# A change to a kernel

A Trainium2 kernel in raw Bass. Each change is traced through the code before it is run; then its result is given, and at the end why.

## The reference

~~~python
import numpy as np
import jax
import jax.numpy as jnp
def _softmax(x, axis=-1):
    return jax.nn.softmax(x, axis=axis)
def _gelu(x):
    return jax.nn.gelu(x, approximate=True)
def _silu(x):
    return jax.nn.silu(x)
def _sigmoid(x):
    return jax.nn.sigmoid(x)
def _layernorm(x, axis=-1, eps=1e-05):
    m = jnp.mean(x, axis=axis, keepdims=True)
    v = jnp.var(x, axis=axis, keepdims=True)
    return (x - m) / jnp.sqrt(v + eps)
def _scatter_add(tgt, idx, src, axis=0):
    return tgt.at[idx].add(src)
def _segment_sum(src, seg, n):
    return jax.ops.segment_sum(src, seg, n)
kernel_name = 'mk_rec_standalone_d1_rec_r8_c248be'
def setup_inputs(seed: int=0):
    np.random.seed(seed)
    _w = jnp.asarray
    def _rec_inputs():
        import jax
        import jax.numpy as jnp
        _rk = jax.random.key(seed)
        r_feature = -0.0002422 + 0.999987 * jax.random.normal(jax.random.fold_in(_rk, 1), (512, 200, 64), jnp.float32)
        return r_feature
    r_feature = _rec_inputs()
    def _L0_rec_setup():
        import jax, jax.numpy as jnp
        import numpy as np
        B, F, E = (256, 200, 64)
        key = jax.random.key(seed)
        k1, k2 = jax.random.split(key)
        feature = jax.random.normal(k1, (B, F, E), dtype=jnp.float32)
        weight = 0.01 * jax.random.normal(k2, (F, E, E), dtype=jnp.float32)
        return {'feature': feature, 'weight': weight}
    _L0_rec_all = _L0_rec_setup()
    _L0_rec_in = {k: v for k, v in _L0_rec_all.items() if k in ('weight',)}
    del _L0_rec_all
    return {'r_feature': r_feature, 'L0_rec_weight': _L0_rec_in['weight']}
def reference(r_feature, L0_rec_weight):
    import jax
    import jax.numpy as jnp
    def _L0_rec_ref(feature, weight):
        import jax, jax.numpy as jnp
        import numpy as np
        B, F, E = (256, 200, 64)
        bilinear = jnp.einsum('bie,ied->bid', feature, weight)
        out = jnp.einsum('bid,bjd->bij', bilinear, feature)
        return out
    y = _L0_rec_ref(r_feature, L0_rec_weight)
    return y
_drawn_inputs = setup_inputs
def setup_inputs(seed=0):
    import zlib
    import numpy as np
    out = dict(_drawn_inputs(seed))
    spreads = {}
    factors = {}
    for name, (base, spread) in spreads.items():
        noise = np.random.default_rng([zlib.crc32(name.encode()), seed]).standard_normal(out[name].shape)
        drawn = base * np.exp(spread * noise) if base else spread * noise
        out[name] = jnp.asarray(drawn.astype(out[name].dtype))
    for name, factor in factors.items():
        out[name] = (out[name] * factor).astype(out[name].dtype)
    return out
~~~

## The kernel

This version passes the check below.

~~~python
import concourse.bass as bass
from concourse import mybir
F32 = mybir.dt.float32
BATCH, FIELDS, EMB = 512, 200, 64
GROUPS = 4
HALVES = 2
QUADS = BATCH // GROUPS // 4
SLOTS_PER_HALF = 2 * QUADS
TOP, MID, TAIL = 128, 64, 8
TAIL_TILE = 32
LOW_ROWS, TOP_ROWS = range(TOP, FIELDS), range(0, TOP)
BANK = 512
BANK_PAIRS = 4
BANK_FIELDS = BANK // SLOTS_PER_HALF
MIX_UNIT = 2 * BANK_FIELDS
MIX_UNITS = {"low": -(-len(LOW_ROWS) // MIX_UNIT), "top": len(TOP_ROWS) // MIX_UNIT}
UNITS = {"mid": QUADS // 2, "tail": QUADS // 4, "top": QUADS}
SLOTS = 4
ROUNDS = {part: units // 2 // SLOTS for part, units in UNITS.items()}
DMAS = {"mid": 1, "tail": 4, "top": 1}
PARTS = ("mid", "tail", "top")
MIXES = sum(MIX_UNITS.values())
SCORES = sum(UNITS.values())
ENGINE_SCORES = SCORES // 2
SLOT_OUTS = 16 * sum(ROUNDS[p] * DMAS[p] for p in PARTS)
FREE = 1
W_PIECES = ((TOP, FIELDS), (0, TOP))
X_PIECES = 8
PIECE_QUADS = QUADS // X_PIECES
X_LOADS = 16 * X_PIECES
def scores_before(part):
    return sum(UNITS[p] for p in PARTS[:PARTS.index(part)])
def outs_before(part):
    return 16 * sum(ROUNDS[p] * DMAS[p] for p in PARTS[:PARTS.index(part)])
def mix_units(chunk):
    rows = LOW_ROWS if chunk == "low" else TOP_ROWS
    for u in range(MIX_UNITS[chunk]):
        first = rows[0] + u * MIX_UNIT
        yield u, first, min(MIX_UNIT, rows[-1] + 1 - first)
def engine_mixes(chunk, engine, before=None):
    units = MIX_UNITS[chunk] if before is None else before
    return sum(u % 2 == engine for u in range(units))
def group_mixes(engine):
    return engine_mixes("low", engine) + engine_mixes("top", engine)
def half_rows(h):
    return slice(h * EMB, (h + 1) * EMB)
def build(nc, x, weight, out_top, out_mid, out_tail):
    sb = lambda name, shape: nc.alloc_sbuf_tensor(name, shape, F32)
    w_sb = sb("w_sb", [128, FIELDS, EMB])
    x_sb = sb("x_sb", [128, 2, QUADS, FIELDS, 2])
    mixed = sb("mixed", [128, QUADS, TOP, 2])
    tile = sb("tile", [128, SLOTS, 2, HALVES, 2, FIELDS])
    psum = nc.alloc_psum_tensor("psum", [128, 2 * BANK_PAIRS, BANK], F32)
    sem = nc.alloc_semaphore
    w_loaded = [sem(f"w_loaded{n}") for n in range(len(W_PIECES))]
    x_loaded = sem("x_loaded")
    mix_ready = sem("mix_ready")
    score_ready = sem("score_ready")
    mix_copied = [sem("mix_act"), sem("mix_dve")]
    score_copied = [sem("score_act"), sem("score_dve")]
    slot_out = [sem(f"slot_out{s}") for s in range(SLOTS)]
    with nc.Block() as block:
        @block.sync
        def _(sp):
            def load_x(g, piece):
                a = piece * PIECE_QUADS
                sp.dma_start(x_sb[:, g % 2, a:a + PIECE_QUADS], x[g, :, a:a + PIECE_QUADS]).then_inc(x_loaded, 16)
            def load_w(n):
                a, b = W_PIECES[n]
                sp.dma_start(w_sb[:, a:b, :], weight[:, a:b, :]).then_inc(w_loaded[n], 16)
            def write_tile(g, part, t):
                s = t % SLOTS
                done = FREE + g * ENGINE_SCORES + scores_before(part) // 2 + t + 1
                sp.wait_ge(score_copied[0], done)
                sp.wait_ge(score_copied[1], done)
                if part == "tail":
                    for c in range(4):
                        last = TAIL_TILE * (c + 1)
                        sp.dma_start(out_tail[g, t, c], tile[last - TAIL:last, s]).then_inc(slot_out[s], 16)
                else:
                    out = out_top if part == "top" else out_mid
                    sp.dma_start(out[g, t], tile[:, s]).then_inc(slot_out[s], 16)
            for piece in range(X_PIECES):
                load_x(0, piece)
            for n in range(len(W_PIECES)):
                load_w(n)
            for g in range(GROUPS):
                written = 0
                for part in PARTS:
                    for t in range(UNITS[part] // 2):
                        write_tile(g, part, t)
                        written += 1
                        if written % 3 == 0 and written // 3 <= X_PIECES and g + 1 < GROUPS:
                            load_x(g + 1, written // 3 - 1)
            for s in range(SLOTS):
                sp.wait_ge(slot_out[s], GROUPS * SLOT_OUTS)
        @block.tensor
        def _(pe):
            def mix(g, buf, chunk):
                pe.wait_ge(w_loaded[0 if chunk == "low" else 1], 16)
                for u, first, fields in mix_units(chunk):
                    if u < BANK_PAIRS:
                        before = g * ENGINE_SCORES + (0 if chunk == "low" else scores_before("top") // 2)
                        pe.wait_ge(score_copied[u % 2], FREE + before)
                    else:
                        engine = u % 2
                        before = engine_mixes("low", engine) if chunk == "top" else 0
                        before += engine_mixes(chunk, engine, u - BANK_PAIRS + 1)
                        pe.wait_ge(mix_copied[engine], g * group_mixes(engine) + before)
                    for n in range(fields):
                        bank, r = u % BANK_PAIRS * 2 + n // BANK_FIELDS, n % BANK_FIELDS
                        for h in range(HALVES):
                            last = nc.tensor.matmul(
                                psum[half_rows(h), bank, r * SLOTS_PER_HALF:(r + 1) * SLOTS_PER_HALF],
                                w_sb[half_rows(h), first + n, :], x_sb[half_rows(h), buf, :, first + n, :],
                                start=True, stop=True)
                    last.then_inc(mix_ready, 1)
            def score(g, buf, part, matmuls):
                chunk = "top" if part == "top" else "low"
                for engine in range(2):
                    done = engine_mixes("low", engine) + (engine_mixes("top", engine) if chunk == "top" else 0)
                    pe.wait_ge(mix_copied[engine], g * group_mixes(engine) + done)
                for u in range(UNITS[part]):
                    if part == "tail" or u >= BANK_PAIRS:
                        done = (scores_before(part) + u - BANK_PAIRS) // 2 + 1
                        pe.wait_ge(score_copied[u % 2], FREE + g * ENGINE_SCORES + done)
                    for partition, piece, rows, quad, pair in matmuls(u):
                        for h in range(HALVES):
                            last = nc.tensor.matmul(
                                psum[partition:partition + len(rows), u % BANK_PAIRS * 2 + h,
                                     piece * FIELDS:(piece + 1) * FIELDS],
                                mixed[half_rows(h), quad, rows[0]:rows[-1] + 1, pair],
                                x_sb[half_rows(h), buf, quad, :, pair],
                                start=True, stop=True)
                    last.then_inc(score_ready, 1)
            def mid_matmuls(u):
                return [(pair * MID, a, range(MID), 2 * u + a, pair) for a in range(2) for pair in range(2)]
            def tail_matmuls(u):
                rows = range(MID + TAIL - TAIL_TILE, MID + TAIL)
                return [((2 * q + pair) * TAIL_TILE, a, rows, 4 * u + 2 * a + q, pair)
                        for a in range(2) for q in range(2) for pair in range(2)]
            def top_matmuls(u):
                return [(0, pair, range(TOP), u, pair) for pair in range(2)]
            for g in range(GROUPS):
                buf = g % 2
                pe.wait_ge(x_loaded, (g + 1) * X_LOADS)
                mix(g, buf, "low")
                score(g, buf, "mid", mid_matmuls)
                score(g, buf, "tail", tail_matmuls)
                mix(g, buf, "top")
                score(g, buf, "top", top_matmuls)
        def copies(eng, copy, engine):
            def copy_mix(g, chunk):
                for u, first, fields in mix_units(chunk):
                    if u % 2 != engine:
                        continue
                    ready = g * MIXES + (MIX_UNITS["low"] if chunk == "top" else 0) + u + 1
                    eng.wait_ge(mix_ready, ready)
                    bank = u % BANK_PAIRS * 2
                    i = first - (TOP if chunk == "low" else 0)
                    source = psum[:, bank:bank + 2, :].rearrange(
                        "p b (r q s) -> p q (b r) s", r=BANK_FIELDS, q=QUADS)
                    copy(mixed[:, :, i:i + fields, :], source[:, :, 0:fields, :]).then_inc(mix_copied[engine], 1)
            def copy_scores(g, part, k, slots_used=True):
                for s in range(SLOTS):
                    u = 2 * s + engine
                    ready = g * SCORES + scores_before(part) + k * (2 * SLOTS) + u + 1
                    eng.wait_ge(score_ready, ready)
                    if slots_used:
                        out = g * SLOT_OUTS + outs_before(part) + k * (16 * DMAS[part])
                        eng.wait_ge(slot_out[s], out)
                    bank = u % BANK_PAIRS * 2
                    copy(tile[:, s, engine].rearrange("p h a j -> p h (a j)"),
                         psum[:, bank:bank + 2, 0:2 * FIELDS]).then_inc(score_copied[engine], 1)
            def copy_rounds(g, part, first=0):
                with eng.Fori(first, ROUNDS[part]) as k:
                    copy_scores(g, part, k)
            def copy_rest(g):
                copy_scores(g, "tail", 0)
                copy_mix(g, "top")
                copy_rounds(g, "top")
            eng.sem_inc(score_copied[engine], FREE)
            copy_mix(0, "low")
            copy_scores(0, "mid", 0, slots_used=False)
            copy_rounds(0, "mid", first=1)
            copy_rest(0)
            with eng.Fori(1, GROUPS) as g:
                copy_mix(g, "low")
                copy_rounds(g, "mid")
                copy_rest(g)
        @block.scalar
        def _(act):
            copies(act, nc.scalar.copy, 0)
        @block.vector
        def _(dve):
            copies(dve, nc.vector.tensor_copy, 1)
def kernel(r_feature, L0_rec_weight):
    import numpy as np
    import concourse.bacc as bacc
    from concourse.bass_utils import run_bass_kernel_spmd
    x = np.asarray(r_feature).reshape(GROUPS, HALVES, QUADS, 2, FIELDS, EMB)
    x = np.ascontiguousarray(x.transpose(0, 1, 5, 2, 4, 3)).reshape(GROUPS, HALVES * EMB, QUADS, FIELDS, 2)
    w = np.asarray(L0_rec_weight).transpose(1, 0, 2)
    w = np.ascontiguousarray(np.concatenate([w, w], axis=0))
    nc = bacc.Bacc("TRN2", target_bir_lowering=False, num_devices=1)
    shapes = {
        "top": (GROUPS, QUADS // 2, TOP, 2, HALVES, 2, FIELDS),
        "mid": (GROUPS, QUADS // 4, 2 * MID, 2, HALVES, 2, FIELDS),
        "tail": (GROUPS, QUADS // 8, 4, TAIL, 2, HALVES, 2, FIELDS),
    }
    args = [nc.dram_tensor("x_dram", x.shape, F32, kind="ExternalInput").ap(),
            nc.dram_tensor("w_dram", w.shape, F32, kind="ExternalInput").ap()]
    args += [nc.dram_tensor(f"out_{n}_dram", s, F32, kind="ExternalOutput").ap() for n, s in
             ((n, shapes[n]) for n in ("top", "mid", "tail"))]
    build(nc, *args)
    r = run_bass_kernel_spmd(nc, [{"x_dram": x, "w_dram": w}], core_ids=[0]).results[0]
    top = r["out_top_dram"].transpose(0, 4, 1, 3, 5, 2, 6).reshape(GROUPS, HALVES, QUADS, 2, TOP, FIELDS)
    mid = r["out_mid_dram"].reshape(GROUPS, QUADS // 4, 2, MID, 2, HALVES, 2, FIELDS)
    mid = mid.transpose(0, 5, 1, 4, 6, 2, 3, 7).reshape(GROUPS, HALVES, QUADS, 2, MID, FIELDS)
    tail = r["out_tail_dram"].reshape(GROUPS, QUADS // 8, 2, 2, TAIL, 2, HALVES, 2, FIELDS)
    tail = tail.transpose(0, 6, 1, 5, 7, 2, 3, 4, 8).reshape(GROUPS, HALVES, QUADS, 2, TAIL, FIELDS)
    return np.concatenate([top, mid, tail], axis=4).reshape(BATCH, FIELDS, FIELDS)
~~~

## The check

Each version is built for the chip and then run in the instruction-level simulator with its race detector on. The run must end, and the outputs must be finite and agree with the reference within bounds. A version can fail by a data race, a semaphore race, a deadlock, NaN or inf, wrong values, a read of memory that it has not written, or a refusal by the build. The simulator fills memory that was never written with NaN and refuses most reads of bytes that still belong to an earlier tile. The race detector takes semaphore waits and drains, with what follows from them, as order. Queue order serves between TensorE's matmuls and transposes, except in the row-tile case below; on another engine it does not order a compute instruction's write after an earlier compute instruction's read, whatever the distance. It also counts as data races, when nothing orders them, two engines on one PSUM bank and 32-partition quadrant, reads included; two matmuls from different row tiles of one tiling mode into one bank and quadrant; and two Pool instructions in which different Q7 cores both read or both write the same 16 partitions, the cores being counted from each operand's start partition. A wait on an engine's compute instruction covers its earlier compute instructions. Most reads of SBUF or PSUM bytes last written under another tensor's name are refused, padding included.

## Change 1, to the kernel above

~~~diff
--- before.py
+++ after.py
@@ -2,192 +2,243 @@
 from concourse import mybir
 F32 = mybir.dt.float32
 BATCH, FIELDS, EMB = 512, 200, 64
-GROUPS = 4
-HALVES = 2
-QUADS = BATCH // GROUPS // 4
-SLOTS_PER_HALF = 2 * QUADS
-TOP, MID, TAIL = 128, 64, 8
-TAIL_TILE = 32
-LOW_ROWS, TOP_ROWS = range(TOP, FIELDS), range(0, TOP)
+GROUPS, SLOTS = 8, 64
+MAIN, REST = 96, 8
+TOP = MAIN + REST
+PIECES = 3
+PIECE = MAIN // PIECES
+MIX = [(16 * m, 8, 2) for m in range(5)] + [(80, 4, 2), (88, 4, 2), (MAIN, 4, 1)]
+MIXES = len(MIX)
+MADE = FIELDS // 2
 BANK = 512
 BANK_PAIRS = 4
-BANK_FIELDS = BANK // SLOTS_PER_HALF
-MIX_UNIT = 2 * BANK_FIELDS
-MIX_UNITS = {"low": -(-len(LOW_ROWS) // MIX_UNIT), "top": len(TOP_ROWS) // MIX_UNIT}
-UNITS = {"mid": QUADS // 2, "tail": QUADS // 4, "top": QUADS}
-SLOTS = 4
-ROUNDS = {part: units // 2 // SLOTS for part, units in UNITS.items()}
-DMAS = {"mid": 1, "tail": 4, "top": 1}
-PARTS = ("mid", "tail", "top")
-MIXES = sum(MIX_UNITS.values())
-SCORES = sum(UNITS.values())
-ENGINE_SCORES = SCORES // 2
-SLOT_OUTS = 16 * sum(ROUNDS[p] * DMAS[p] for p in PARTS)
-FREE = 1
-W_PIECES = ((TOP, FIELDS), (0, TOP))
-X_PIECES = 8
-PIECE_QUADS = QUADS // X_PIECES
-X_LOADS = 16 * X_PIECES
-def scores_before(part):
-    return sum(UNITS[p] for p in PARTS[:PARTS.index(part)])
-def outs_before(part):
-    return 16 * sum(ROUNDS[p] * DMAS[p] for p in PARTS[:PARTS.index(part)])
-def mix_units(chunk):
-    rows = LOW_ROWS if chunk == "low" else TOP_ROWS
-    for u in range(MIX_UNITS[chunk]):
-        first = rows[0] + u * MIX_UNIT
-        yield u, first, min(MIX_UNIT, rows[-1] + 1 - first)
-def engine_mixes(chunk, engine, before=None):
-    units = MIX_UNITS[chunk] if before is None else before
-    return sum(u % 2 == engine for u in range(units))
-def group_mixes(engine):
-    return engine_mixes("low", engine) + engine_mixes("top", engine)
+UNIT_SAMPLES = 2
+SCORES = SLOTS // UNIT_SAMPLES
+MIX_AFTER = (7, 9, 12, 14, 17, 20, 22, 24)
+UNITS = SCORES + MIXES
+STEPS = 8
+STEP_SLOTS = SLOTS // STEPS
+STEP_UNITS = STEP_SLOTS // UNIT_SAMPLES
+NEXT_STEPS_AFTER = {28: 0, 30: 1}
+STEPS_AFTER = {STEP_UNITS * n + 2: n + 2 for n in range(STEPS - 2)}
+EXPANSIONS = 3
+TILE_UNITS = 2
+TILES = SCORES // TILE_UNITS
+TILE_SLOTS = 4
 def half_rows(h):
     return slice(h * EMB, (h + 1) * EMB)
-def build(nc, x, weight, out_top, out_mid, out_tail):
+def position(m):
+    return sum(width * banks for _, width, banks in MIX[:m])
+def engine_of(u):
+    return 0 if u % 2 == 0 or u % 8 == 7 else 1
+def fields_by_position():
+    made = [[], []]
+    for first, width, banks in MIX:
+        if first == MAIN:
+            for h in range(2):
+                made[h] += range(first + h * width, first + (h + 1) * width)
+        else:
+            for bank in range(banks):
+                for h in range(2):
+                    a = h * TOP + first + bank * width
+                    made[h ^ bank] += range(a, a + width)
+    return [made[h] + made[1 - h] for h in range(2)]
+def order(g):
+    for u in range(SCORES):
+        yield "score", g, u
+        if u in MIX_AFTER and g + 1 < GROUPS:
+            yield "mix", g + 1, MIX_AFTER.index(u)
+def count_copies():
+    copies, number = [], {}
+    units = [("mix", 0, m) for m in range(MIXES)] + [unit for g in range(GROUPS) for unit in order(g)]
+    a = d = 0
+    for n, (kind, g, k) in enumerate(units):
+        engine = 0 if kind == "mix" else engine_of(k)
+        a, d = a + (engine == 0), d + (engine == 1)
+        copies.append((a, d))
+        number[kind, g, k] = n
+    return copies, number
+COPIES, NUMBER = count_copies()
+STRIDE = [COPIES[MIXES - 1 + UNITS][e] - COPIES[MIXES - 1][e] for e in range(2)]
+def build(nc, x, x_rest, weight, weight_rest, out, out_rest):
     sb = lambda name, shape: nc.alloc_sbuf_tensor(name, shape, F32)
-    w_sb = sb("w_sb", [128, FIELDS, EMB])
-    x_sb = sb("x_sb", [128, 2, QUADS, FIELDS, 2])
-    mixed = sb("mixed", [128, QUADS, TOP, 2])
-    tile = sb("tile", [128, SLOTS, 2, HALVES, 2, FIELDS])
+    w_sb = sb("w_sb", [128, TOP, EMB])
+    x_in = sb("x_in", [128, TOP, SLOTS])
+    x_now = sb("x_now", [128, SLOTS, TOP])
+    made = sb("made", [128, 2, SLOTS, MADE])
+    mixed = sb("mixed", [128, SLOTS, FIELDS])
+    tile = sb("tile", [128, TILE_SLOTS, 2, TILE_UNITS, UNIT_SAMPLES * FIELDS])
     psum = nc.alloc_psum_tensor("psum", [128, 2 * BANK_PAIRS, BANK], F32)
     sem = nc.alloc_semaphore
-    w_loaded = [sem(f"w_loaded{n}") for n in range(len(W_PIECES))]
-    x_loaded = sem("x_loaded")
-    mix_ready = sem("mix_ready")
-    score_ready = sem("score_ready")
-    mix_copied = [sem("mix_act"), sem("mix_dve")]
-    score_copied = [sem("score_act"), sem("score_dve")]
-    slot_out = [sem(f"slot_out{s}") for s in range(SLOTS)]
+    zeroed = sem("zeroed")
+    w_loaded = [sem(f"w_loaded{p}") for p in range(PIECES + 1)]
+    x_loaded = [sem(f"x_loaded{p}") for p in range(PIECES + 1)]
+    x_placed = sem("x_placed")
+    mixed_placed = sem("mixed_placed")
+    unit_ready = sem("unit_ready")
+    copied = [sem("copied_act"), sem("copied_dve")]
+    slot_out = [sem(f"slot_out{s}") for s in range(TILE_SLOTS)]
+    def piece_of(m):
+        return MIX[m][0] // PIECE
     with nc.Block() as block:
         @block.sync
         def _(sp):
-            def load_x(g, piece):
-                a = piece * PIECE_QUADS
-                sp.dma_start(x_sb[:, g % 2, a:a + PIECE_QUADS], x[g, :, a:a + PIECE_QUADS]).then_inc(x_loaded, 16)
-            def load_w(n):
-                a, b = W_PIECES[n]
-                sp.dma_start(w_sb[:, a:b, :], weight[:, a:b, :]).then_inc(w_loaded[n], 16)
-            def write_tile(g, part, t):
-                s = t % SLOTS
-                done = FREE + g * ENGINE_SCORES + scores_before(part) // 2 + t + 1
-                sp.wait_ge(score_copied[0], done)
-                sp.wait_ge(score_copied[1], done)
-                if part == "tail":
-                    for c in range(4):
-                        last = TAIL_TILE * (c + 1)
-                        sp.dma_start(out_tail[g, t, c], tile[last - TAIL:last, s]).then_inc(slot_out[s], 16)
+            def load_x(g, p):
+                if p < PIECES:
+                    fields = slice(p * PIECE, (p + 1) * PIECE)
+                    sp.dma_start(x_in[:, fields, :], x[g, :, fields, :]).then_inc(x_loaded[p], 16)
                 else:
-                    out = out_top if part == "top" else out_mid
-                    sp.dma_start(out[g, t], tile[:, s]).then_inc(slot_out[s], 16)
-            for piece in range(X_PIECES):
-                load_x(0, piece)
-            for n in range(len(W_PIECES)):
-                load_w(n)
+                    sp.dma_start(x_in[half_rows(0), MAIN:TOP, :], x_rest[g]).then_inc(x_loaded[p], 16)
+            def load_w(p):
+                if p < PIECES:
+                    fields = slice(p * PIECE, (p + 1) * PIECE)
+                    sp.dma_start(w_sb[:, fields, :], weight[:, fields, :]).then_inc(w_loaded[p], 16)
+                else:
+                    sp.dma_start(w_sb[half_rows(0), MAIN:TOP, :], weight_rest[:]).then_inc(w_loaded[p], 16)
+            for p in range(PIECES + 1):
+                load_x(0, p)
+                load_w(p)
             for g in range(GROUPS):
-                written = 0
-                for part in PARTS:
-                    for t in range(UNITS[part] // 2):
-                        write_tile(g, part, t)
-                        written += 1
-                        if written % 3 == 0 and written // 3 <= X_PIECES and g + 1 < GROUPS:
-                            load_x(g + 1, written // 3 - 1)
-            for s in range(SLOTS):
-                sp.wait_ge(slot_out[s], GROUPS * SLOT_OUTS)
+                for t in range(TILES):
+                    k = g * TILES + t
+                    s = k % TILE_SLOTS
+                    for u in range(TILE_UNITS * t, TILE_UNITS * (t + 1)):
+                        e = engine_of(u)
+                        sp.wait_ge(copied[e], COPIES[NUMBER["score", g, u]][e])
+                    sp.dma_start(out[g, t], tile[0:MAIN, s]).then_inc(slot_out[s], 16)
+                    sp.dma_start(out_rest[g, t], tile[MAIN:TOP, s, 0]).then_inc(slot_out[s], 16)
+                    if g + 1 < GROUPS and t == (5 if g == 0 else 0):
+                        sp.wait_ge(x_placed, STEPS * (g + 1))
+                        sp.wait_ge(unit_ready, NUMBER["mix", g, MIXES - 1] + 1)
+                        for p in range(PIECES + 1):
+                            load_x(g + 1, p)
+            for s in range(TILE_SLOTS):
+                sp.wait_ge(slot_out[s], 32 * (GROUPS * TILES // TILE_SLOTS))
+        @block.gpsimd
+        def _(pool):
+            nc.gpsimd.memset(x_in[half_rows(1), MAIN:TOP, :], 0.0).then_inc(zeroed, 1)
+            pool.wait_ge(zeroed, 1)
+            for g in range(GROUPS):
+                for p in range(PIECES + 1):
+                    pool.wait_ge(x_loaded[p], 16 * (g + 1))
+                for c in range(STEPS):
+                    if g > 0:
+                        pool.wait_ge(unit_ready, NUMBER["score", g - 1, (c + 1) * STEP_UNITS - 1] + 1)
+                    slots = slice(c * STEP_SLOTS, (c + 1) * STEP_SLOTS)
+                    nc.gpsimd.tensor_copy(
+                        x_now[:, slots, :], x_in[:, :, slots].rearrange("p f s -> p s f")).then_inc(x_placed, 1)
         @block.tensor
         def _(pe):
-            def mix(g, buf, chunk):
-                pe.wait_ge(w_loaded[0 if chunk == "low" else 1], 16)
-                for u, first, fields in mix_units(chunk):
-                    if u < BANK_PAIRS:
-                        before = g * ENGINE_SCORES + (0 if chunk == "low" else scores_before("top") // 2)
-                        pe.wait_ge(score_copied[u % 2], FREE + before)
+            def wait_banks(n, g=None):
+                old = n - BANK_PAIRS
+                for e in range(2):
+                    if old >= 0 and (old == 0 or COPIES[old][e] > COPIES[old - 1][e]):
+                        if g is None:
+                            pe.wait_ge(copied[e], COPIES[old][e])
+                        else:
+                            pe.wait_ge(copied[e], g * STRIDE[e] + (COPIES[old][e] - STRIDE[e]))
+            def mix(n, m):
+                first, width, banks = MIX[m]
+                bank = n % BANK_PAIRS * 2
+                for r in range(width):
+                    for swap in range(2):
+                        for h in range(1 if first == MAIN else 2):
+                            field = first + swap * width + r
+                            last = nc.tensor.matmul(
+                                psum[half_rows(h ^ swap), bank + (swap if banks == 2 else 0),
+                                     r * SLOTS:(r + 1) * SLOTS],
+                                w_sb[half_rows(h), field, :], x_in[half_rows(h), field, :],
+                                start=True, stop=True)
+                last.then_inc(unit_ready, 1)
+            def score(n, u):
+                bank = n % BANK_PAIRS * 2
+                for a in range(UNIT_SAMPLES):
+                    slot = UNIT_SAMPLES * u + a
+                    for h, rows in enumerate((TOP, MAIN)):
+                        last = nc.tensor.matmul(
+                            psum[0:rows, bank + h, a * FIELDS:(a + 1) * FIELDS],
+                            x_now[half_rows(h), slot, 0:rows], mixed[half_rows(h), slot, :], start=True, stop=True)
+                last.then_inc(unit_ready, 1)
+            def wait_constant():
+                pe.wait_ge(w_loaded[0], 16)
+            def wait_step(g, u):
+                if u % STEP_UNITS == 0:
+                    steps = u // STEP_UNITS + 1
+                    pe.wait_ge(x_placed, g * STEPS + steps)
+                    pe.wait_ge(mixed_placed, g * (EXPANSIONS * STEPS) + EXPANSIONS * steps)
+            for m in range(MIXES):
+                n = NUMBER["mix", 0, m]
+                wait_banks(n)
+                pe.wait_ge(x_loaded[piece_of(m)], 16)
+                pe.wait_ge(w_loaded[piece_of(m)], 16)
+                mix(n, m)
+            with pe.Fori(0, GROUPS - 1) as g:
+                for kind, to, k in order(1):
+                    n = NUMBER[kind, to, k]
+                    wait_banks(n, g)
+                    if kind == "mix":
+                        if k == 0 or piece_of(k) != piece_of(k - 1):
+                            pe.wait_ge(x_loaded[piece_of(k)], 16 * g + 32)
+                        wait_constant()
+                        mix(n, k)
                     else:
-                        engine = u % 2
-                        before = engine_mixes("low", engine) if chunk == "top" else 0
-                        before += engine_mixes(chunk, engine, u - BANK_PAIRS + 1)
-                        pe.wait_ge(mix_copied[engine], g * group_mixes(engine) + before)
-                    for n in range(fields):
-                        bank, r = u % BANK_PAIRS * 2 + n // BANK_FIELDS, n % BANK_FIELDS
-                        for h in range(HALVES):
-                            last = nc.tensor.matmul(
-                                psum[half_rows(h), bank, r * SLOTS_PER_HALF:(r + 1) * SLOTS_PER_HALF],
-                                w_sb[half_rows(h), first + n, :], x_sb[half_rows(h), buf, :, first + n, :],
-                                start=True, stop=True)
-                    last.then_inc(mix_ready, 1)
-            def score(g, buf, part, matmuls):
-                chunk = "top" if part == "top" else "low"
-                for engine in range(2):
-                    done = engine_mixes("low", engine) + (engine_mixes("top", engine) if chunk == "top" else 0)
-                    pe.wait_ge(mix_copied[engine], g * group_mixes(engine) + done)
-                for u in range(UNITS[part]):
-                    if part == "tail" or u >= BANK_PAIRS:
-                        done = (scores_before(part) + u - BANK_PAIRS) // 2 + 1
-                        pe.wait_ge(score_copied[u % 2], FREE + g * ENGINE_SCORES + done)
-                    for partition, piece, rows, quad, pair in matmuls(u):
-                        for h in range(HALVES):
-                            last = nc.tensor.matmul(
-                                psum[partition:partition + len(rows), u % BANK_PAIRS * 2 + h,
-                                     piece * FIELDS:(piece + 1) * FIELDS],
-                                mixed[half_rows(h), quad, rows[0]:rows[-1] + 1, pair],
-                                x_sb[half_rows(h), buf, quad, :, pair],
-                                start=True, stop=True)
-                    last.then_inc(score_ready, 1)
-            def mid_matmuls(u):
-                return [(pair * MID, a, range(MID), 2 * u + a, pair) for a in range(2) for pair in range(2)]
-            def tail_matmuls(u):
-                rows = range(MID + TAIL - TAIL_TILE, MID + TAIL)
-                return [((2 * q + pair) * TAIL_TILE, a, rows, 4 * u + 2 * a + q, pair)
-                        for a in range(2) for q in range(2) for pair in range(2)]
-            def top_matmuls(u):
-                return [(0, pair, range(TOP), u, pair) for pair in range(2)]
+                        wait_step(g, k)
+                        wait_constant()
+                        score(n, k)
+            for _, g, u in order(GROUPS - 1):
+                n = NUMBER["score", g, u]
+                wait_banks(n)
+                wait_step(g, u)
+                score(n, u)
+        def copies(eng, copy, engine):
+            def score(g, u):
+                n = NUMBER["score", g, u]
+                k = g * TILES + u // TILE_UNITS
+                eng.wait_ge(unit_ready, n + 1)
+                if k >= TILE_SLOTS:
+                    eng.wait_ge(slot_out[k % TILE_SLOTS], 32 * (k // TILE_SLOTS))
+                bank = n % BANK_PAIRS * 2
+                copy(tile[0:TOP, k % TILE_SLOTS, :, u % TILE_UNITS, :],
+                     psum[0:TOP, bank:bank + 2, 0:UNIT_SAMPLES * FIELDS]).then_inc(copied[engine], 1)
+            def mix(g, m):
+                _, width, banks = MIX[m]
+                n = NUMBER["mix", g, m]
+                bank = n % BANK_PAIRS * 2
+                if m == 0 and g >= 2:
+                    eng.wait_ge(mixed_placed, EXPANSIONS * STEPS * (g - 1))
+                eng.wait_ge(unit_ready, n + 1)
+                at = position(m)
+                copy(made[:, g % 2, :, at:at + width * banks].rearrange("p s (k r) -> p s k r", k=banks),
+                     psum[:, bank:bank + banks, 0:width * SLOTS].rearrange("p k (r s) -> p s k r", s=SLOTS)
+                     ).then_inc(copied[engine], 1)
+            def place(g, c):
+                if c == 0:
+                    eng.wait_ge(copied[0], COPIES[NUMBER["mix", g, MIXES - 1]][0])
+                if g > 0:
+                    eng.wait_ge(unit_ready, NUMBER["score", g - 1, (c + 1) * STEP_UNITS - 1] + 1)
+                slots = slice(c * STEP_SLOTS, (c + 1) * STEP_SLOTS)
+                copy(mixed[:, slots, 0:MADE], made[:, g % 2, slots, :]).then_inc(mixed_placed, 1)
+                for h in range(2):
+                    copy(mixed[half_rows(h), slots, MADE:FIELDS],
+                         made[half_rows(1 - h), g % 2, slots, :]).then_inc(mixed_placed, 1)
+            if engine == 0:
+                for m in range(MIXES):
+                    mix(0, m)
+            else:
+                for c in NEXT_STEPS_AFTER.values():
+                    place(0, c)
             for g in range(GROUPS):
-                buf = g % 2
-                pe.wait_ge(x_loaded, (g + 1) * X_LOADS)
-                mix(g, buf, "low")
-                score(g, buf, "mid", mid_matmuls)
-                score(g, buf, "tail", tail_matmuls)
-                mix(g, buf, "top")
-                score(g, buf, "top", top_matmuls)
-        def copies(eng, copy, engine):
-            def copy_mix(g, chunk):
-                for u, first, fields in mix_units(chunk):
-                    if u % 2 != engine:
+                for kind, to, k in order(g):
+                    if kind == "mix":
+                        if engine == 0:
+                            mix(to, k)
                         continue
-                    ready = g * MIXES + (MIX_UNITS["low"] if chunk == "top" else 0) + u + 1
-                    eng.wait_ge(mix_ready, ready)
-                    bank = u % BANK_PAIRS * 2
-                    i = first - (TOP if chunk == "low" else 0)
-                    source = psum[:, bank:bank + 2, :].rearrange(
-                        "p b (r q s) -> p q (b r) s", r=BANK_FIELDS, q=QUADS)
-                    copy(mixed[:, :, i:i + fields, :], source[:, :, 0:fields, :]).then_inc(mix_copied[engine], 1)
-            def copy_scores(g, part, k, slots_used=True):
-                for s in range(SLOTS):
-                    u = 2 * s + engine
-                    ready = g * SCORES + scores_before(part) + k * (2 * SLOTS) + u + 1
-                    eng.wait_ge(score_ready, ready)
-                    if slots_used:
-                        out = g * SLOT_OUTS + outs_before(part) + k * (16 * DMAS[part])
-                        eng.wait_ge(slot_out[s], out)
-                    bank = u % BANK_PAIRS * 2
-                    copy(tile[:, s, engine].rearrange("p h a j -> p h (a j)"),
-                         psum[:, bank:bank + 2, 0:2 * FIELDS]).then_inc(score_copied[engine], 1)
-            def copy_rounds(g, part, first=0):
-                with eng.Fori(first, ROUNDS[part]) as k:
-                    copy_scores(g, part, k)
-            def copy_rest(g):
-                copy_scores(g, "tail", 0)
-                copy_mix(g, "top")
-                copy_rounds(g, "top")
-            eng.sem_inc(score_copied[engine], FREE)
-            copy_mix(0, "low")
-            copy_scores(0, "mid", 0, slots_used=False)
-            copy_rounds(0, "mid", first=1)
-            copy_rest(0)
-            with eng.Fori(1, GROUPS) as g:
-                copy_mix(g, "low")
-                copy_rounds(g, "mid")
-                copy_rest(g)
+                    if engine_of(k) == engine:
+                        score(g, k)
+                    if engine == 1 and k in STEPS_AFTER:
+                        place(g, STEPS_AFTER[k])
+                    if engine == 1 and k in NEXT_STEPS_AFTER and g + 1 < GROUPS:
+                        place(g + 1, NEXT_STEPS_AFTER[k])
         @block.scalar
         def _(act):
             copies(act, nc.scalar.copy, 0)
@@ -198,25 +249,23 @@
     import numpy as np
     import concourse.bacc as bacc
     from concourse.bass_utils import run_bass_kernel_spmd
-    x = np.asarray(r_feature).reshape(GROUPS, HALVES, QUADS, 2, FIELDS, EMB)
-    x = np.ascontiguousarray(x.transpose(0, 1, 5, 2, 4, 3)).reshape(GROUPS, HALVES * EMB, QUADS, FIELDS, 2)
+    x = np.asarray(r_feature).reshape(GROUPS, SLOTS, FIELDS, EMB).transpose(0, 3, 2, 1)
+    x_main = np.ascontiguousarray(np.concatenate([x[:, :, 0:MAIN], x[:, :, TOP:FIELDS]], axis=1))
+    x_rest = np.ascontiguousarray(x[:, :, MAIN:TOP])
     w = np.asarray(L0_rec_weight).transpose(1, 0, 2)
-    w = np.ascontiguousarray(np.concatenate([w, w], axis=0))
+    w_main = np.ascontiguousarray(np.concatenate([w[:, 0:MAIN], w[:, TOP:FIELDS]], axis=0))
+    w_rest = np.ascontiguousarray(w[:, MAIN:TOP])
     nc = bacc.Bacc("TRN2", target_bir_lowering=False, num_devices=1)
-    shapes = {
-        "top": (GROUPS, QUADS // 2, TOP, 2, HALVES, 2, FIELDS),
-        "mid": (GROUPS, QUADS // 4, 2 * MID, 2, HALVES, 2, FIELDS),
-        "tail": (GROUPS, QUADS // 8, 4, TAIL, 2, HALVES, 2, FIELDS),
-    }
-    args = [nc.dram_tensor("x_dram", x.shape, F32, kind="ExternalInput").ap(),
-            nc.dram_tensor("w_dram", w.shape, F32, kind="ExternalInput").ap()]
-    args += [nc.dram_tensor(f"out_{n}_dram", s, F32, kind="ExternalOutput").ap() for n, s in
-             ((n, shapes[n]) for n in ("top", "mid", "tail"))]
+    inputs = {"x_dram": x_main, "x_rest_dram": x_rest, "w_dram": w_main, "w_rest_dram": w_rest}
+    args = [nc.dram_tensor(n, a.shape, F32, kind="ExternalInput").ap() for n, a in inputs.items()]
+    shapes = {"out_dram": (GROUPS, TILES, MAIN, 2, TILE_UNITS, UNIT_SAMPLES * FIELDS),
+              "out_rest_dram": (GROUPS, TILES, REST, TILE_UNITS, UNIT_SAMPLES * FIELDS)}
+    args += [nc.dram_tensor(n, s, F32, kind="ExternalOutput").ap() for n, s in shapes.items()]
     build(nc, *args)
-    r = run_bass_kernel_spmd(nc, [{"x_dram": x, "w_dram": w}], core_ids=[0]).results[0]
-    top = r["out_top_dram"].transpose(0, 4, 1, 3, 5, 2, 6).reshape(GROUPS, HALVES, QUADS, 2, TOP, FIELDS)
-    mid = r["out_mid_dram"].reshape(GROUPS, QUADS // 4, 2, MID, 2, HALVES, 2, FIELDS)
-    mid = mid.transpose(0, 5, 1, 4, 6, 2, 3, 7).reshape(GROUPS, HALVES, QUADS, 2, MID, FIELDS)
-    tail = r["out_tail_dram"].reshape(GROUPS, QUADS // 8, 2, 2, TAIL, 2, HALVES, 2, FIELDS)
-    tail = tail.transpose(0, 6, 1, 5, 7, 2, 3, 4, 8).reshape(GROUPS, HALVES, QUADS, 2, TAIL, FIELDS)
-    return np.concatenate([top, mid, tail], axis=4).reshape(BATCH, FIELDS, FIELDS)
+    r = run_bass_kernel_spmd(nc, [inputs], core_ids=[0]).results[0]
+    main = r["out_dram"].reshape(GROUPS, TILES, MAIN, 2, TILE_UNITS, UNIT_SAMPLES, FIELDS)
+    main = main.transpose(3, 0, 1, 4, 5, 6, 2).reshape(2, BATCH, FIELDS, MAIN)
+    rest = r["out_rest_dram"].reshape(GROUPS, TILES, REST, TILE_UNITS, UNIT_SAMPLES, FIELDS)
+    rest = rest.transpose(0, 1, 3, 4, 5, 2).reshape(BATCH, FIELDS, REST)
+    rows = [np.argsort(fields) for fields in fields_by_position()]
+    return np.concatenate([main[0][:, rows[0]], rest[:, rows[0]], main[1][:, rows[1]]], axis=2)
~~~

### Trace

1. Hunks in order.
 - Constants: 8 groups of 64 slots, `MIX` (8 mix units), `MIX_AFTER = (7, 9, ...)`, steps, tiles, `engine_of`, `order`, `COPIES`, `NUMBER`, `STRIDE`.
 - Buffers: new `x_in`, `x_now`, `made`; reshaped `w_sb`, `mixed`, `tile`; new semaphores `zeroed`, `x_loaded[p]`, `x_placed`, `mixed_placed`, `unit_ready`, `copied`.
 - SP: loads by piece, tile writes, and a reload of `x_in` at one tile per group.
 - Pool: a memset and the `x_in` to `x_now` copies.
 - PE: mixes of group g+1 interleaved with scores of group g, in a `Fori`.
 - ACT and DVE: `score`, `mix`, `place`.
 - Host: new layouts and output assembly.

2. Space per partition. `w_sb`, `x_in` and `x_now` take 104·64·4 = 26624 bytes each, 79872 in all. `made` is 2·64·100·4 = 51200, `mixed` 64·200·4 = 51200, and `tile` 4·2·2·400·4 = 25600. The total is 207872 bytes. The Trainium skill's SBUF page puts the usable space at about 208 KiB, 212992 bytes. It fits. PSUM is unchanged at 8 banks.

3. Is every byte of `x_in` written before Pool reads it? The lower half gets fields 0..95 from `x` and 96..103 from `x_rest`. The upper half gets 0..95 by DMA and 96..103 from the memset, with `pool.wait_ge(zeroed, 1)` between. Pool waits for all four `x_loaded[p]`. The memset starts at partition 64 and the copy at 0, so different cores serve those partitions; the wait on `zeroed` orders them.

4. Row tiles in `mix`. With two banks, swap 0 sends row tile 0 to partitions 0..63 of `bank` and row tile 1 to 64..127. Swap 1 sends row tile 0 to 64..127 of `bank + 1` and row tile 1 to 0..63. No quadrant of a bank gets both. The last mix has h = 0 only. In `score`, h = 0 goes to `bank` and h = 1 to `bank + 1`. No row-tile conflict arises.

5. Does the score copy read unwritten PSUM? `psum[0:TOP, bank:bank + 2, 0:400]` includes partitions 96..103 of `bank + 1`, which h = 1 (96 rows) never writes. Mixes 0..3 of group 0 wrote all 512 columns of all eight banks on 128 partitions. Those bytes are stale but finite, and `out_rest` takes only `tile[MAIN:TOP, s, 0]`. Closed.

6. Bank reuse on the first `Fori` trip. The template for score 0 is n = 48, old = 44, score 28 of group 0. `COPIES[47]` less `STRIDE` is `COPIES[7]` = (8, 0); units 45, 46, 47 are scores 29, 30, 31 on engines 1, 0, 0. The wait is therefore `copied[0]` >= 6, while unit 4 needs 5. For score 1, old = 45 is engine 1's and the value is 0, which waits for nothing. Is mix 5's bank pair still being read? The preceding wait of 6 covers mix 5, and step 0's `mixed_placed` >= 3 follows `place`, which waits for `copied[0]` >= 8. The reuse is ordered.

7. `made`, `mixed` and `tile`. Mix 0 of group 2 waits for `mixed_placed` >= 24, so group 0's half of `made` has been read. `place(1, 0)` waits for group 0's score 3, which releases `mixed` slots 0..7. Tile 4 waits for `slot_out[0]` >= 32, the sum of both DMAs of tile 0, and tile 4's DMAs come only after its copies. No intermediate value can satisfy it.

8. PE before the first interleaved mix. Units 0..7 are group 0's mixes, loaded by the initial `load_x(0, p)`, so `x_loaded[0]` = 16. Scores 0..3 need step 1: `x_placed` >= 1 and `mixed_placed` >= 3. Scores 4..7 need 2 and 6. DVE runs `place(0, 0)` and `place(0, 1)` first, so these pass. PE gets through score 7, n = 15.

9. Next item for PE. `order` yields the mix when `u in MIX_AFTER`, and 7 is its first entry, so mix 0 of group 1 follows score 7. Its bank wait is for old = 12, score 4 on ACT, and is met. Then `pe.wait_ge(x_loaded[piece_of(k)], 16 * g + 32)` with g = 0 asks for `x_loaded[0]` >= 32. Which instruction supplies the second 16?

10. Only `load_x` increments `x_loaded`. Group 1's call stands under `t == (5 if g == 0 else 0)`, after that iteration's copy waits and tile DMAs. SP runs the tiles in order. Tiles 0..3 cover scores 0..7 and can finish. Tile 4 waits for the copies of scores 8 and 9, and tile 5 for 10 and 11. The call is reached only after all four copies.

11. Can scores 8..11 finish without that load? Score 8 on ACT waits for `unit_ready` >= `NUMBER["score", 0, 8] + 1`. The numbering is score 7 = 15, mix 0 of group 1 = 16, score 8 = 17, so it waits for 18. `unit_ready` comes only from PE and stands at 16 after score 7. PE's stream has mix 0 before score 8 and is parked at the `x_loaded[0]` wait. Could PE pass over the wait? The skill's reorder window pulls weight loads ahead, while matmuls stay in program order; nothing executes a later score past an unmet sequencer wait.

12. The cycle is closed: PE needs `x_loaded[0]` = 32; SP is at tile 4, needing score 8's copy; ACT needs score 8 from PE. Pool does not help, since its group 1 copies also need `x_loaded` >= 32. DVE likewise stops at score 9. The later groups would differ: with t == 0 the load follows scores 0 and 1, ahead of score 7. Only group 0 has the load placed behind the mix that needs it.

13. Remaining places. `place` moves 64 partitions between starts 0 and 64 with one input, and the `Fori` wait `16 * g + 32` equals the load count for group g+1. `fields_by_position` follows the swap of halves: `made` holds 100 positions per half and `mixed` appends the other half's 100. No earlier fault shows there.

14. Weighing: steps 2 to 8 leave no refusal, race or unwritten read before PE reaches n = 16. The cycle of steps 9 to 12 depends on no timing and happens on every schedule. The forecast is a hang in group 0 after score 7, with `x_loaded[0]` at 16 and `unit_ready` at 16.

Verdict before the run: it deadlocks (chance of passing: 3 in 100).

### Result

The version deadlocked.

~~~text
DeadlockException: Deadlock detected!
simulate(): machine quiescent with 6 timeline(s) still parked — deadlock:
  Core 0: PE waits for SP, SP waits for ACT, ACT waits for PE.
  The program has branches, so an instruction said to be still to come may never run.
  Core 0: PE is stuck at I-1092 (EventSemaphore, just before kernel.py:147): x_loaded0 (Sem105) is 16 and must be >= 32. SP I-86 (DMACopy, kernel.py:89) would add 16, but comes 7 instructions after I-77, where SP is stuck; 6 more instructions would add to it.
  Core 0: SP is stuck at I-77 (EventSemaphore, just before kernel.py:108): copied_act (Sem112) is 13 and must be >= 15. ACT I-1759 (TensorCopy, kernel.py:211) would add 1, but ACT is stuck at it; 210 more instructions would add to it.
  Core 0: ACT is stuck at I-1759 (TensorCopy, kernel.py:211): unit_ready (Sem111) is 16 and must be >= 17. PE I-1021 (Matmult, kernel.py:158) adds 1 on each pass of its loop, and PE is stuck in that loop at I-1092; 71 more instructions would add to it.
  Core 0: DVE is stuck at I-2363 (EventSemaphore, just before kernel.py:201): unit_ready (Sem111) is 16 and must be >= 19. PE I-1021 (Matmult, kernel.py:158) adds 1 on each pass of its loop, and PE is stuck in that loop at I-1092; 71 more instructions would add to it.
  Core 0: PL is stuck at I-637 (EventSemaphore, just before kernel.py:128): x_loaded0 (Sem105) is 16 and must be >= 32. SP I-86 (DMACopy, kernel.py:89) would add 16, but comes 7 instructions after I-77, where SP is stuck; 6 more instructions would add to it.
~~~

## Why change 1 failed

Another version passed the same check. Against the failing version (the hunks that bear on the fault; 3 others are left out):

~~~diff
--- before.py
+++ after.py
@@ -107,7 +107,7 @@
                         sp.wait_ge(copied[e], COPIES[NUMBER["score", g, u]][e])
                     sp.dma_start(out[g, t], tile[0:MAIN, s]).then_inc(slot_out[s], 16)
                     sp.dma_start(out_rest[g, t], tile[MAIN:TOP, s, 0]).then_inc(slot_out[s], 16)
-                    if g + 1 < GROUPS and t == (5 if g == 0 else 0):
+                    if g + 1 < GROUPS and t == (3 if g == 0 else 0):
                         sp.wait_ge(x_placed, STEPS * (g + 1))
                         sp.wait_ge(unit_ready, NUMBER["mix", g, MIXES - 1] + 1)
                         for p in range(PIECES + 1):
~~~

The fault is where SP reloads `x_in` for group 1. The load stands under `t == (5 if g == 0 else 0)`, so SP reaches it only after tiles 4 and 5, which need the copies of scores 8 to 11.

PE's order puts mix 0 of group 1 straight after score 7, because `MIX_AFTER` starts at 7. That mix waits for `x_loaded[0]` >= 32. Only `load_x` raises the semaphore, and it stands at 16.

ACT has made 8 mix copies and 5 score copies (scores 0, 2, 4, 6, 7), so `copied[0]` is 13. SP at tile 4 needs 15: mix 0 of group 1, then score 8. ACT waits for `unit_ready` >= 17, which is that same mix, and `unit_ready` is 16. Hence PE waits for SP, SP for ACT and ACT for PE, the cycle in the message.

The repair changes 5 to 3. Tile 3 ends with score 7, the last unit before the mix. The other waits ahead of the load, `x_placed` >= 8 and `unit_ready` >= 8, need nothing from group 1. This cures the cycle.

The rule is from the code: a producer must not stand behind a wait that needs its consumer. The semaphore waits are real instructions in each stream, so a chip would hang too (not run).

The trace in hindsight. The forecast was right. Steps 9 to 11 decided it: the load at tile 5, the wait for 32, and no score 8 from PE. One step is false in part. Step 12 says "ACT needs score 8 from PE". ACT meets mix 0 of group 1 first and is parked at `unit_ready` >= 17; the 18 that step 11 computes for score 8 is correct but is a later wait. The cycle is the same, since that mix is what PE cannot issue. The message confirms the values 16 and 32, the DVE stop at 19 (score 9) and the Pool stop at 32. It also bears out step 8, since `unit_ready` stands at 16, and the fit in step 2, since the version was built and run. It does not settle step 7.

To carry over. When work for the next group is interleaved into the current one, list for its first unit which load it needs and what the loading queue must wait for before it issues that load. Do this separately for the first group if its reload point has its own constant.
